# A change to a kernel

A Trainium2 kernel in Tile. Each change is traced through the code before it is run; then its result is given, and at the end why.

## The inputs

From the reference program:

~~~python
kernel_name = 'mk_conv_preact_d4_conv_nhwc192_1dd14b'
~~~

The reference program's inputs, by name, type and shape:

~~~text
x: float32 [8, 56, 56, 192]
L0_conv_p_w: float32 [576, 192]
L0_conv_p_b: float32 [576]
L0_conv_q_w: float32 [576, 192]
L0_conv_q_b: float32 [576]
L0_conv_v_w: float32 [576, 192]
L0_conv_v_b: float32 [576]
L0_conv_o_w: float32 [192, 576]
L0_conv_o_b: float32 [192]
L0_conv_slope: float32 [1, 576]
L0_conv_t1_w0: float32 [32, 1]
L0_conv_t1_b0: float32 [32]
L0_conv_t1_ws: float32 [3, 32, 32]
L0_conv_t1_bs: float32 [3, 32]
L0_conv_t1_wo: float32 [576, 32]
L0_conv_t1_bo: float32 [576]
L0_conv_t2_w0: float32 [32, 1]
L0_conv_t2_b0: float32 [32]
L0_conv_t2_ws: float32 [3, 32, 32]
L0_conv_t2_bs: float32 [3, 32]
L0_conv_t2_wo: float32 [576, 32]
L0_conv_t2_bo: float32 [576]
L1_conv_gamma: float32 [192]
L1_conv_beta: float32 [192]
L1_conv_w_qkv: float32 [192, 576]
L1_conv_b_qkv: float32 [576]
L1_conv_rel_table: float32 [169, 6]
L1_conv_w_proj: float32 [192, 192]
L1_conv_b_proj: float32 [192]
L1_conv_mask_matrix: float32 [64, 49, 49]
L2_conv_W_in: float32 [192, 384]
L2_conv_b_in: float32 [384]
L2_conv_conv_w: float32 [384, 1, 3, 3]
L2_conv_ln_g: float32 [384]
L2_conv_ln_b: float32 [384]
L2_conv_W_out: float32 [384, 192]
L2_conv_b_out: float32 [192]
L3_conv_dw_kernel: float32 [7, 7, 1, 192]
L3_conv_dw_bias: float32 [192]
L3_conv_ln_gamma: float32 [192]
L3_conv_ln_beta: float32 [192]
L3_conv_w0: float32 [192, 768]
L3_conv_b0: float32 [768]
L3_conv_w1: float32 [768, 192]
L3_conv_b1: float32 [192]
L3_conv_gamma: float32 [192]
~~~

## The kernel

This version passes the check below. Parts that the changes do not touch are left out, as marked.

~~~python
from contextlib import ExitStack
import numpy as np
import concourse.bass as bass
import concourse.tile as tile
from concourse import mybir
from concourse.masks import make_identity
from concourse._compat import with_exitstack
F32 = mybir.dt.float32
AF = mybir.ActivationFunctionType
ALU = mybir.AluOpType
AX = mybir.AxisListType
PSUM = bass.MemoryType.PSUM
DRAM = bass.MemoryType.DRAM
B, H, W, C = 8, 56, 56, 192
NT = H * W
HC = 96
TT = 392
NTT = NT // TT
D1 = 576
DCH = [(0, 128), (128, 128), (256, 128), (384, 128), (512, 64)]
NSUB = D1 // 64
PASSES = [((0, 1), (0, 1, 2, 3)), ((2, 3), (4, 5, 6, 7)), ((4,), (8,))]
DPERM = [128 * c + 32 * (s % 4) + i for cs, ss in PASSES[:2] for s in ss for c in cs for i in range(32)]
DPERM += range(512, D1)
HEADS, HD, WN = 6, 32, 49
PW, GW = 64 + WN, 4 * (64 + WN)
XR = 12 * GW + 64 - WN
CPERM = [6 * (q // 2) + 2 * j + q % 2 for j in range(3) for q in range(64)]
_CHANNELS = {
# ... lines 30 to 35 left out
IN_ORDER = {mybir.EngineType.PE, mybir.EngineType.Activation, mybir.EngineType.DVE}
C2 = 384
EXP = 768
NPAIR = H // 2
NB = NPAIR + 3
WS = 64
QR = 56 * 64
OP = 2 * WS
BAND = 4 * OP
BL = BAND + OP
CG = 16
# ... lines 47 to 50 left out
NH = NT // 2
NTH = NH // TT
PH = NPAIR // 2
_VECS = [
# ... lines 55 to 60 left out
VOFF = {}
NV = 0
# ... lines 63 to 65 left out
def _reversed(ap):
    dims = [list(d) for d in ap.ap]
    step, num = dims[-1]
    return bass.AP(ap.tensor, ap.offset + (num - 1) * step, dims[:-1] + [[-step, num]])
@with_exitstack
def kernel_body(ctx: ExitStack, tc: tile.TileContext, a: dict, out: bass.AP):
    nc = tc.nc
    nimg = a["x"].shape[0]
    const = ctx.enter_context(tc.tile_pool(name="const", bufs=1))
    dram = ctx.enter_context(tc.tile_pool(name="dram", bufs=1, space=DRAM))
    def load_halves(pool, src, name):
        t = pool.tile([128, 3, NH], F32, name=name)
        for s in range(2):
            nc.sync.dma_start(
                t[64 * s:64 * s + 64], src.rearrange("(j p) n -> p j n", p=64)[:, :, s * NH:(s + 1) * NH]
            )
        return t
    def resident(name, eng=nc.sync, pool=const):
        t = pool.tile(list(a[name].shape), F32, name=name + "_sb", bufs=1)
        eng.dma_start(t, a[name])
        return t
    vecs = resident("vecs")
    gmath = resident("gmath")
    def vec(name, i=0, rows=128):
        o = VOFF[name] + i
        return vecs[0:rows, o:o + 1]
    ident = const.tile([128, 128], F32, name="ident")
    make_identity(nc, ident)
    eps5 = const.tile([128, 1], F32, name="eps5")
    nc.gpsimd.memset(eps5, 1e-5)
    eps6 = const.tile([128, 1], F32, name="eps6")
    nc.gpsimd.memset(eps6, 1e-6)
    lsb = const.tile([128, 3], F32, name="lsb")
# ... lines 99 to 101 left out
    coef = [dram.tile([NSUB, 111, 64], F32, name=f"coef{i}") for i in range(2)]
    none = dram.tile([QR], F32, name="none")
    left, right = (dram.tile([(nimg * W + 64) * NSUB, QR], F32, name=n) for n in ("left", "right"))
    qv_row = lambda b, s: (b * NSUB + s) * W
    toep_row = lambda s: nimg * NSUB * W + 64 * s
    x1 = [dram.tile([C, NT], F32, name=f"x1_{b}") for b in range(nimg)]
    bmask = dram.tile([8, 128, 3 * 4 * 2 * WN], F32, name="bmask")
    wgd = dram.tile([128, 3, 3 * C], F32, name="wgd")
    zd = [dram.tile([OP, C, NB], F32, name=f"zd{b}") for b in range(nimg)]
    yd = [dram.tile([OP, C, NPAIR], F32, name=f"yd{b}") for b in range(nimg)]
    x2 = [dram.tile([C, NT], F32, name=f"x2_{b}") for b in range(nimg)]
    pd = [dram.tile([128, C2, P2], F32, name=f"pd{b}") for b in range(nimg)]
    md = [dram.tile([2 * W, C2, NPAIR], F32, name=f"md{b}") for b in range(nimg)]
    xd = [dram.tile([128, 3, NH], F32, name=f"xd{b}") for b in range(nimg)]
    def gn_piece(st, x, t):
        for j in range(3):
            nc.vector.bn_stats(st[:, j, t], x[:, j, bass.ts(t, TT)])
    def gn_aggregate(st, mv):
        nc.vector.bn_aggr(mv, st.rearrange("p j t s -> p (j t s)"))
    def gn_finish(mv, sc, sh, pool, psum, ptag):
        n = mv.shape[1]
        def over_groups(v, name):
            if ptag == "mm":
                ps = psum.tile([128, 512], F32, name=name, tag="mm", bufs=3)
            elif ptag == "y":
                ps = psum.tile([128, TT], F32, name=name, tag="y")
            elif ptag == "gn":
                ps = psum.tile([128, 3], F32, name=name, tag="gn", bufs=1)
            else:
                ps = psum.tile([128, 2, 512], F32, name=name, tag=ptag)[:, 0]
            nc.tensor.matmul(ps[:, 0:n], gmath, v, start=True, stop=True)
            return ps[:, 0:n]
        mean = pool.tile([128, n], F32, name="gh_mean")
        nc.vector.tensor_copy(mean, over_groups(mv[:, :, 0], "gh_m"))
        d = pool.tile([128, n], F32, name="gh_d")
# ... lines 137 to 143 left out
    def run(steps):
        for _ in steps:
            pass
    def ln_pieces(st, yl, ns):
        for n in ns:
            nc.vector.bn_stats(st[:, n], yl[:, :, n])
    def ln_var(st, nch, pool):
        P, _, n, _ = st.shape
        new = lambda name: pool.tile([P, 2, PH], F32, name=name)[:, :, 0:n]
        mean, d, var = new("ln_mean"), new("ln_d"), new("ln_var")
        nc.vector.tensor_tensor(mean, st[:, :, :, 1], st[:, :, :, 4], ALU.add)
        nc.vector.tensor_tensor(d, st[:, :, :, 1], st[:, :, :, 4], ALU.subtract)
        nc.vector.tensor_tensor(d, d, d, ALU.mult)
        nc.vector.tensor_tensor(var, st[:, :, :, 2], st[:, :, :, 5], ALU.add)
        nc.vector.tensor_scalar(var, var, 1.0 / nch, None, ALU.mult)
        nc.vector.scalar_tensor_tensor(var, d, 0.25, var, ALU.mult, ALU.add)
        return mean, var
    def ln_rows(mean, var, eps, pool):
        P, _, n = var.shape
        new = lambda name: pool.tile([P, 2, PH], F32, name=name)[:, :, 0:n]
        rs, mr = new("ln_rs"), new("ln_mr")
        nc.scalar.activation(rs, var, AF.Sqrt, bias=eps[0:P])
        nc.vector.reciprocal(rs, rs)
        nc.vector.scalar_tensor_tensor(mr, mean, -0.5, rs, ALU.mult, ALU.mult)
        return rs, mr
    def in_halves(st):
        return st.rearrange("p (s n) k -> p s n k", s=2)
    def toeplitz_rows(psum, pool, rows):
        pos = pool.tile([32, 111], F32, name="pos", bufs=1)
        nc.scalar.dma_start(pos, a["pos"])
        wsT = pool.tile([32, 2, 3, 32], F32, name="wsT", bufs=1)
        nc.scalar.dma_start(wsT, a["wsT"])
        woT = pool.tile([32, 2, D1], F32, name="woT", bufs=1)
        nc.scalar.dma_start(woT, a["woT"])
        so = VOFF["slope"]
        pw = pool.tile([128, 5, 56], F32, name="pw", bufs=1)
# ... lines 180 to 191 left out
        dec = pool.tile([128, 5, 111], F32, name="dec", bufs=1)
# ... lines 193 to 195 left out
        for i in range(2):
            m = f"m{i + 1}_"
            h = pool.tile([32, 111], F32, name=f"h{i}")
# ... lines 199 to 201 left out
        for l in range(3):
            yield
            for i in range(2):
                ps = psum.tile([128, 2, 512], F32, name="hps", tag="qv")
                nc.tensor.matmul(ps[0:32, 0, 0:111], wsT[:, i, l, :], hs[i], start=True, stop=True)
                hs[i] = pool.tile([32, 111], F32, name=f"h{i}")
# ... lines 208 to 210 left out
        cts = [pool.tile([111, D1], F32, name=f"ct{i}", bufs=1) for i in range(2)]
        for c, (d0, M) in enumerate(DCH):
            yield
            cos = []
            for i in range(2):
                ps = psum.tile([128, 2, 512], F32, name="aps", tag="qv")
                nc.tensor.matmul(ps[0:M, 0, 0:111], woT[:, i, d0:d0 + M], hs[i], start=True, stop=True)
                co = pool.tile([128, 111], F32, name=f"co{i}")
# ... lines 219 to 223 left out
            for i in range(2):
                ps = psum.tile([128, 2, 512], F32, name="cps0", tag="qv")
# ... lines 226 to 229 left out
        zero = pool.tile([128, QR // 128], F32, name="zero", bufs=1)
        nc.gpsimd.memset(zero, 0.0)
        nc.scalar.dma_start(none.rearrange("(p n) -> p n", p=128), zero)
        parts = [z[toep_row(0):].rearrange("(s k) n -> k s n", k=64) for z in (left, right)]
        def row(i, w0):
            nc.sync.dma_start(
                parts[i][w0], coef[i][:, 55 - w0:111 - w0].rearrange("s l d -> s (l d)")
            )
        def zeros(i, k):
            nc.sync.dma_start(parts[i][k], none.partition_broadcast(NSUB))
        rows += [lambda i=i, k=k: zeros(i, k) for i in range(2) for k in range(W, 64)]
        rows += [lambda i=i, w0=w0: row(i, w0) for i in range(2) for w0 in range(W)]
    def build_bias_mask(psum, pool, masks):
        rev = pool.tile([WN, WN], F32, name="rev", bufs=1)
        nc.gpsimd.dma_start(rev, a["rev49"])
        raw = pool.tile([WN, HEADS, WN], F32, name="raw", bufs=1)
        tab = a["rel"]
        for i in range(7):
            for h in range(HEADS):
                nc.gpsimd.dma_start(
                    raw[7 * i:7 * i + 7, h].rearrange("p (i j) -> p i j", i=7),
                    bass.AP(tab.tensor, tab.offset + 13 * i + 169 * h, [[1, 7], [13, 7], [1, 7]]),
                )
        yield
        bt = pool.tile([128, HEADS, WN], F32, name="bt", bufs=1)
        nc.vector.memset(bt, 0.0)
        bp = psum.tile([128, 2, 512], F32, name="bp", tag="qv")[0:WN, 0, 0:HEADS * WN]
        nc.tensor.matmul(bp, rev, raw.rearrange("p h m -> p (h m)"), start=True, stop=True)
        for r in range(2):
            nc.vector.tensor_copy(bt[64 * r:64 * r + WN].rearrange("p h m -> p (h m)"), bp)
        mask = a["mask"].rearrange("(g q r) n m -> g r n q m", q=4, r=2)
        mks = []
        def load(g):
            mk = pool.tile([128, 4, WN], F32, name="mk")
            nc.gpsimd.memset(mk, 0.0)
            for r in range(2):
                nc.gpsimd.dma_start(mk[64 * r:64 * r + WN], mask[g, r])
            mks.append(mk)
        def add(g):
            bm = pool.tile([128, 3, 2, 2, 2, WN], F32, name="bmt", bufs=1)
            for h in range(HEADS):
                nc.vector.tensor_tensor(
                    bm[:, h % 3, h // 3], mks[g].rearrange("p (z y) m -> p y z m", z=2),
                    bt[:, h:h + 1].unsqueeze(1).to_broadcast([128, 2, 2, WN]), ALU.add,
                )
            nc.gpsimd.dma_start(bmask[g], bm.rearrange("p a b y z m -> p (a b y z m)"))
        load(0)
        masks += [lambda g=g: (load(g + 1) if g < 7 else None, add(g)) for g in range(8)]
    def layer0_load(b, pool):
        x = pool.tile([128, 3, NH], F32, name="x0")
        nc.gpsimd.dma_start(x, a["x"][b])
        return x
    def layer0_in(b, x, pool, psum):
        sc, sh = scsh[:, 0, b:b + 1], scsh[:, 1, b:b + 1]
        st = pool.tile([128, 3, NTH, 6], F32, name="gh_st")
        for t in range(NTH):
            for j in range(3):
                nc.vector.bn_stats(st[:, j, t], x[:, j, bass.ts(t, TT)])
                yield
        mv = pool.tile([128, 2], F32, name="gh_mv")
# ... lines 290 to 292 left out
        of = [psum.tile([128, 2, 512], F32, name=n, tag="qv")[:, 0, 0:1] for n in ("gh_m", )]
        nc.tensor.matmul(of[0], gmath, mv[:, 0:1], start=True, stop=True)
        mean, d = (pool.tile([128, 1], F32, name=n) for n in ("gh_mean", "gh_d"))
# ... lines 296 to 301 left out
        of.append(psum.tile([128, 2, 512], F32, name="gh_v", tag="qv")[:, 0, 0:1])
# ... lines 303 to 307 left out
        for t in range(NTH):
            xs = x[:, :, bass.ts(t, TT)]
            (nc.gpsimd if b else nc.vector).tensor_scalar(xs, xs, sc, sh, ALU.mult, ALU.add)
            if t < 2:
                yield
    def layer0_qv(b, x, pool, psum, w_qv, b_qv, between):
        lv, rv = (
            z[qv_row(b, 0):qv_row(b, 0) + NSUB * W].rearrange("(s h) (w d) -> s h w d", h=W, d=64) for z in (left, right)
        )
        later = []
        def multiply(i, s0, s1, acts):
            n = 64 * (s1 - s0)
            for s in range(2):
                eng = (nc.vector, nc.gpsimd)[s]
                eng.tensor_tensor(acts[s][:, 0, 0:n], acts[s][:, 0, 0:n], acts[s][:, 1, 0:n], ALU.mult)
            for s in range(2):
                h0 = H // 2 * s + 2 * i
                qv = acts[s][:, 0, 0:n].rearrange("t (s d) -> t s d", d=64)
                nc.sync.dma_start(lv[s0:s1, h0:h0 + 2].rearrange("s h w d -> (h w) s d"), qv)
                for r in range(2):
                    nc.sync.dma_start(rv[s0:s1, :, h0 + r].rearrange("s w d -> w s d"), qv[r * W:(r + 1) * W])
        for i in range(PH):
            for at, (s0, s1) in enumerate(((0, 5), (5, NSUB))):
                n = 64 * (s1 - s0)
                ps = [psum.tile([2 * W, 2, 512], F32, name=f"qv{s}", tag="qv") for s in range(2)]
                for which in range(2):
                    for j in range(3):
                        for s in range(2):
                            nc.tensor.matmul(
                                ps[s][:, which, 0:n], x[64 * s:64 * s + 64, j, bass.ts(i, 2 * W)],
                                w_qv[64 * s:64 * s + 64, j, which, 64 * s0:64 * s1], start=(j == 0), stop=(j == 2),
                            )
                acts = [pool.tile([2 * W, 2, 320], F32, name="act", bufs=14) for _ in range(2)]
                for s in range(2):
                    nc.vector.tensor_tensor(
                        acts[s][:, :, 0:n], ps[s][:, :, 0:n], b_qv[:, :, 64 * s0:64 * s1], ALU.add
                    )
                for s in range(2):
                    nc.scalar.activation(acts[s][:, :, 0:n], acts[s][:, :, 0:n], AF.Silu)
                for step in later:
                    step()
                later = [lambda now=(i, s0, s1, acts): multiply(*now)]
                for step in between[2 * i + at]:
                    step()
        later[0]()
    def layer0_block(b, s, raws):
        raw = [raws.tile([128, QR], F32, name=n) for n in ("lt", "rt")]
        rows_qv, rows_t = qv_row(b, s), toep_row(s)
        for t, z, even, odd in ((raw[0], left, rows_t, rows_qv), (raw[1], right, rows_qv, rows_t)):
            one = z[even:even + 64]
            nc.sync.dma_start(
                t, bass.AP(one.tensor, one.offset, [[QR, 64], [(odd - even) * QR, 2], [1, QR]]),
            )
        return raw
    def layer0_operand(copy, raw, name, bufs, d0, nu, pool):
        c = pool.tile([128, 2, 8, W], F32, name=name, bufs=bufs)
        copy(c[:, 0:nu], raw.rearrange("p (w u d) -> p u d w", u=nu, d=64 // nu)[:, :, d0:d0 + 8])
        return c
    def layer0_products(op, nu, lc, rc):
        for i in range(8):
            for u in range(nu):
                nc.tensor.matmul(op[64 * u:64 * u + W, i, :], lc[:, u, i], rc[:, u, i], start=True, stop=True)
    def layer0_gate(g, chunks, o, x, xn, pool, psum, w_p, w_o):
        for t in range(NTH):
            ts = bass.ts(t, TT)
            gated = []
            for u, c in enumerate(chunks):
                d0, M = DCH[c]
                ps = psum.tile([128, 2, 512], F32, name="pj", bufs=1)
# ... lines 377 to 382 left out
                pp = pool.tile([128, 2, TT], F32, name=f"pp{u}", bufs=1)
                nc.scalar.activation(pp[0:M], ps[0:M, :, 0:TT], AF.Silu, bias=vec("p_b", c, M))
                ot = psum.tile([128, 2, 512], F32, name="ot", bufs=1)
# ... lines 386 to 395 left out
            for j in range(3):
                y = psum.tile([128, TT], F32, name="y")
# ... lines 398 to 409 left out
    def layer0_gate_last(c, o, x, xn, st, pool, psum, w_p, w_o):
        d0, M = DCH[c]
        for t in range(0, NTH, 2):
            ps = psum.tile([128, 2, 512], F32, name="pj", bufs=1)
            for j in range(3):
                for s in range(2):
                    for u in range(2):
                        nc.tensor.matmul(
                            ps[64 * u:64 * u + 64, s, 0:TT], w_p[64 * s:64 * s + 64, j, d0:d0 + M],
                            xn[64 * s:64 * s + 64, j, bass.ts(t + u, TT)], start=(j == 0), stop=(j == 2),
                        )
            pp = pool.tile([128, 2, TT], F32, name="pp0", bufs=1)
            nc.scalar.activation(pp, ps[:, :, 0:TT], AF.Silu, bias=vec("p_b", c))
            ot = psum.tile([128, 2, 512], F32, name="ot", bufs=1)
# ... lines 424 to 430 left out
            for j in range(3):
                if j == 0:
                    ys = [psum.tile([128, TT], F32, name="y") for _ in range(2)]
                else:
                    both = psum.tile([128, 2, 512], F32, name="yl", tag=("pj", "ot")[j - 1], bufs=1)
# ... lines 436 to 442 left out
                if j == 0:
                    for u in range(2):
                        xs = x[:, j, bass.ts(t + u, TT)]
                        nc.vector.tensor_tensor(xs, xs, ys[u], ALU.add)
                else:
# ... lines 448 to 452 left out
    def layer0_mix(pool, raws, psum, ops, w_p, w_o, loaded):
        def load(b):
            x = pool.tile([128, 3, NH], F32, name="x0")
            nc.sync.dma_start(x, a["x"][b])
            return x
        def normed(b, x):
            xn = pool.tile([128, 3, NH], F32, name="xn0", bufs=1)
            nc.vector.tensor_scalar(xn, x, scsh[:, 0, b:b + 1], scsh[:, 1, b:b + 1], ALU.mult, ALU.add)
            return xn
        def store(b, x):
            for s in range(2):
                nc.sync.dma_start(
                    x1[b].rearrange("(j p) n -> p j n", p=64)[:, :, s * NH:(s + 1) * NH], x[64 * s:64 * s + 64]
                )
# ... lines 467 to 473 left out
        def right_operand():
            i = len(rcs)
            if i < len(todo):
                b, s, d0, nu = todo[i]
                blocks.append(layer0_block(b, s, raws) if d0 == 0 else blocks[-1])
                rcs.append(layer0_operand(copies[i % 2], blocks[i][1], "rc", 3, d0, nu, pool))
        def left_operand():
            i = len(lcs)
            if i < len(todo):
                lcs.append(layer0_operand(nc.gpsimd.tensor_copy, blocks[i][0], "lc", 2, *todo[i][2:], pool))
# ... lines 484 to 487 left out
        for b in range(nimg):
            for g, (chunks, subs) in enumerate(PASSES):
# ... lines 490 to 492 left out
                def between():
                    done[0] += 1
                    while done[1] * groups < left_over * done[0]:
                        next(gate, None)
                        done[1] += 1
                o = pool.tile([120, H, 128], F32, name="o")
                if not x:
                    x.append(load(0))
                for at in range(0, 64 // nu * len(subs), 8):
                    right_operand()
                    layer0_products(ops[n % 2], nu, lcs[n], rcs[n])
                    left_operand()
                    part = 64 * (nu - 1) + W
                    if g < 2:
                        copies[n % 2](o[0:part, :, at:at + 8], ops[n % 2][0:part].rearrange("p d h -> p h d"))
                    else:
                        two = o[0:part, 0:H // 2].rearrange("p (q i) (u d) -> p q u i d", i=7, u=2)
                        copies[n % 2](
                            two[:, :, :, :, at:at + 8],
                            ops[n % 2][0:part].rearrange("p d (q u i) -> p q u i d", u=2, i=7),
                        )
# ... lines 514 to 527 left out
                if g == 2:
                    st = pool.tile([128, 3, NTH, 6], F32, name="gh_st")
# ... lines 530 to 538 left out
    def layer1_weights(pool, psum):
        w_qkv = resident("w_qkv", nc.gpsimd, pool)
        w_proj = resident("w_proj", nc.gpsimd, pool)
        ones2 = pool.tile([128, 128], F32, name="ones2", bufs=1)
# ... lines 543 to 546 left out
        bv = pool.tile([HC, 2], F32, name="bv", bufs=1)
        for which, t in ((0, bq), (2, bv)):
            ps = psum.tile([128, 2, 512], F32, name="bias", tag="qv")[:, 0]
# ... lines 550 to 559 left out
        ps = psum.tile([128, 2, 512], F32, name="bias", tag="qv")[:, 0]
# ... lines 561 to 572 left out
        for which in range(3):
            yield
            cs = slice(which * C, (which + 1) * C)
            ps = psum.tile([128, 2, 512], F32, name="wmean", tag="qv")[:, 0, 0:C]
# ... lines 577 to 581 left out
        nc.gpsimd.dma_start(wgd, w_qkv)
    def rolled(dram_image, tile_image, g, store, queues=(nc.sync,)):
        d = dram_image.rearrange("(j p) (h w) -> p j h w", p=64, w=W)
        g0 = 7 * g
        for s, rows in ((0, ((g0, g0 + 7),)), (1, ((21, 25), (25, 28)) if g == 3 else ((g0, g0 + 7),))):
            for h0, h1 in rows:
                r0 = (28 * s + h0 + 3) % H
                sb, dr = tile_image[64 * s:64 * s + 64, :, h0:h1], d[:, :, r0:r0 + h1 - h0]
                eng = queues[s % len(queues)]
                eng.dma_start(dr, sb) if store else eng.dma_start(sb, dr)
    def layer1_image(pool):
        return pool.tile([128, 3, H // 2, W], F32, name="x1")
    def in_slots(xr, at):
        v = xr[:, at:at + GW]
        dims = [list(d) for d in v.ap]
        return bass.AP(v.tensor, v.offset, [dims[0], [PW, 4], [64, 2], [1, WN]])
    def in_pairs(z):
        return z.rearrange("p (k z t) -> p k z t", z=2, t=WN)
    def layer1_norm(b, x, pool, psum, consts, first=False):
        ones32, sel = consts[4:]
        xr = pool.tile([128, XR], F32, name="xr")
# ... lines 603 to 606 left out
        rs = pool.tile([128, TT], F32, name="rs1", bufs=1)
        msq = pool.tile([128, TT], F32, name="msq", bufs=1)
# ... lines 609 to 628 left out
        def squares(g, sq):
            for z in range(2):
                src = blocks[:, g].rearrange("p c (k n) -> p c k n", n=PW)[:, :, :, 64 * z:64 * z + WN]
                nc.scalar.activation(
                    sq[:, z].rearrange("p c (k t) -> p c k t", t=WN), src, AF.Square
                )
                yield
        def finish(rows):
            nc.vector.tensor_scalar(rs[rows], rs[rows], 0.0, 1e-5, ALU.max, ALU.add)
            yield
            nc.scalar.activation(rs[rows], rs[rows], AF.Sqrt)
            yield
            nc.vector.reciprocal(rs[rows], rs[rows])
            yield
        def scaled(g):
            bp = psum.tile([128, 512], F32, name="rstd", tag="mm", bufs=3)[:, 0:TT]
            nc.tensor.matmul(bp, sel[32 * g:32 * g + 32], rs[32 * g:32 * g + 32], start=True, stop=True)
            for z in range(2):
                xs = blocks[:, g].rearrange("p c (k n) -> p c k n", n=PW)[:, :, :, 64 * z:64 * z + WN]
                by = bp[:, 4 * WN * z:4 * WN * (z + 1)].rearrange("p (k t) -> p k t", t=WN)
                by = by.unsqueeze(1).to_broadcast([128, 3, 4, WN])
                nc.vector.tensor_tensor(xs, xs, by, ALU.mult)
        for g0, n in ((0, 1), (1, 1), (2, 2)) if first else ((0, 2), (2, 2)):
            sqs = []
            for g in range(g0, g0 + n):
                yield from windows(g)
                sqs.append(pool.tile([128, 2, 3, 4 * WN], F32, name="sq", bufs=2))
                yield from squares(g, sqs[-1])
            ps = psum.tile([128, 512], F32, name="stat", tag="mm", bufs=3)
# ... lines 658 to 687 left out
    def layer1_scores(g, xr, pool, psum, S, es, consts):
        wg, bq = consts[0:2]
        qk = [pool.tile([HC, 2, 2, TT], F32, name=f"qk{s}", bufs=1) for s in range(2)]
        v = [pool.tile([128, 4, C], F32, name=f"v{s}") for s in range(2)]
        def project(which, m):
            ps = [psum.tile([128, 512], F32, name="qk_ps", tag="mm", bufs=3)[0:HC, 0:TT] for s in range(2)]
# ... lines 694 to 707 left out
        def values(k0):
            ps = [psum.tile([128, 512], F32, name="v_ps", tag="mm", bufs=3)[:, 0:2 * C] for s in range(2)]
# ... lines 710 to 724 left out
        def scores(s):
            bm = pool.tile([128, 24, WN], F32, name="bm")
            nc.sync.dma_start(bm.rearrange("p a b -> p (a b)"), bmask[4 * s + g])
            for y, hh, r, p, z in np.ndindex(2, 2, 3, 2, 2):
                at = WN * (2 * (2 * y + p) + z)
                nc.tensor.matmul(
                    S[64 * p:64 * p + WN, 8 * r + 4 * hh + 2 * y + z, 0:WN],
                    qk[s][32 * r:32 * r + 32, 0, hh, at:at + WN], qk[s][32 * r:32 * r + 32, 1, hh, at:at + WN],
                    start=True, stop=True,
                )
            ev = es[g % 2][s][:, :, 0:WN]
            nc.vector.tensor_tensor(ev, S[:, :, 0:WN], bm, ALU.add)
            mx = pool.tile([128, 24], F32, name="mx")
            nc.vector.tensor_reduce(mx, ev, AX.X, ALU.max)
            nc.gpsimd.tensor_tensor(ev, ev, mx.unsqueeze(2).to_broadcast([128, 24, WN]), ALU.subtract)
        def exponents(s):
            ev = es[g % 2][s][:, :, 0:WN]
            nc.scalar.activation(ev, ev, AF.Exp)
        def shares(s):
            ev = es[g % 2][s][:, :, 0:WN]
            sm = pool.tile([128, 24], F32, name="sm")
            nc.vector.tensor_reduce(sm, ev, AX.X, ALU.add)
            nc.vector.reciprocal(sm, sm)
            nc.gpsimd.tensor_tensor(ev, ev, sm.unsqueeze(2).to_broadcast([128, 24, WN]), ALU.mult)
        each = lambda f: [lambda s=s: f(s) for s in range(2)]
        return v, dict(
            Q=[lambda which=which, m=m: project(which, m) for which in range(2) for m in range(2)],
            V=[lambda k0=k0: values(k0) for k0 in (0, 2)], E=each(scores),
        ), dict(X=each(exponents), Y=each(shares))
    def layer1_mix(g, x, v, pool, psum, es, consts, st):
        w_proj, bpr = consts[2:4]
        ets = [pool.tile([128, 12, 128], F32, name="et") for _ in range(2)]
        oa = [pool.tile([HC, 2, TT], F32, name=f"oa{s}", bufs=1) for s in range(2)]
        def turn(s, i):
            e, et = es[g % 2][s], ets[s]
            tp = psum.tile([128, 512], F32, name="et_ps", tag="et", bufs=2)
            for k in range(4):
                at = 8 * i + 2 * k
                nc.tensor.transpose(
                    tp[:, 128 * k:128 * k + 128], e[:, at:at + 2].rearrange("p a b -> p (a b)"), ident
                )
            dst = et[:, 4 * i:4 * i + 4].rearrange("p a b -> p (a b)")
# ... lines 767 to 770 left out
        def mix(s):
            et = ets[s]
            po = [psum.tile([128, 512], F32, name="po", tag="et", bufs=2)[0:HC, 0:TT] for _ in range(2)]
# ... lines 774 to 788 left out
        def project(j):
            ps = psum.tile([128, 512], F32, name="pr", tag="mm", bufs=3)[:, 0:TT]
# ... lines 791 to 801 left out
        def statistics(j):
            nc.vector.bn_stats(st[:, j, g], x[:, j, 7 * g:7 * g + 7].rearrange("p h w -> p (h w)"))
        return dict(
            T=[lambda s=s, i=i: turn(s, i) for s in range(2) for i in range(3)],
            P=[lambda s=s: mix(s) for s in range(2)], R=[lambda j=j: project(j) for j in range(3)],
        ), [lambda j=j: statistics(j) for j in range(3)]
    def layer2_image(b, xpool, queue):
        x = xpool.tile([128, 3, R2, W], F32, name="x2")
        nc.gpsimd.memset(x[0:64, :, 0], 0.0)
        nc.gpsimd.memset(x[64:128, :, R2 - 3:R2], 0.0)
        src = x2[b].rearrange("(j p) (h w) -> p j h w", p=64, w=W)
        queue.dma_start(x[0:64, :, 1:R2], src[:, :, 0:R2 - 1])
        queue.dma_start(x[64:128, :, 0:R2 - 3], src[:, :, R2 - 1:H])
        return x
    def layer2_scale(b, x, pool):
        sc, sh = scsh2[:, 0, b:b + 1], scsh2[:, 1, b:b + 1]
        xn = pool.tile([128, 3, R2, 64], F32, name="xn2")
        nc.gpsimd.memset(xn[:, :, :, W:64], 0.0)
        tc.keep_in_program_order(nc.vector.tensor_scalar(xn[:, :, :, 0:W], x, sc, sh, ALU.mult, ALU.add))
        nc.gpsimd.memset(xn[0:64, :, 0, 0:W], 0.0)
        nc.gpsimd.memset(xn[64:128, :, R2 - 3:R2, 0:W], 0.0)
        return xn
    def layer2_in(b, xn, pool, psum, w_in, b_in, halfway):
        pt = pool.tile([128, C2, P2], F32, name="pt")
        nh = R2 // 2
        for i in range(nh):
            ns = 2 if i + nh < P2 else 1
            ps = psum.tile([128, 2, 512], F32, name="pin")
# ... lines 830 to 836 left out
            dims = [list(z) for z in pt.ap]
            dst = bass.AP(pt.tensor, pt.offset + i, [dims[0], [nh, ns], [P2, C2]])
            nc.vector.tensor_tensor(dst, ps[:, 0:ns, 0:C2], b_in[:, v, 0:ns], ALU.add)
            if i == nh // 2:
                halfway()
        n = CG2 if b + 1 == nimg else 0
        if n:
            nc.sync.dma_start(pd[b][:, 0:n], pt[:, 0:n])
        nc.sync.dma_start(pd[b][:, n:C2], pt[:, n:C2])
    def layer2_mix(first):
        band = a["band2"]
        with ExitStack() as st:
            pool = st.enter_context(tc.tile_pool(reuse_waits="tile", name="mx", bufs=2))
            psum = st.enter_context(tc.tile_pool(reuse_waits="tile", name="mxp", bufs=2, space=PSUM))
            ema = resident("ema", nc.gpsimd, pool)
            NG = nimg * NPAIR
            dec = pool.tile([128, CG2 * nimg, NPAIR], F32, name="dec2", bufs=1)
# ... lines 854 to 856 left out
            def load(g):
                cs = slice(g * CG2, (g + 1) * CG2)
                wt = pool.tile([128, CG2, 256], F32, name="wt2")
                src = bass.AP(band.tensor, band.offset + g * CG2 * BL2, [[1, 128], [BL2, CG2], [1, 256]])
                n, queues = (CG2, (nc.sync,)) if g else (4, (nc.sync, nc.gpsimd, nc.scalar))
                nc.sync.dma_start(wt[:, 0:n], src[:, 0:n])
                zc = pool.tile([128, nimg, CG2, P2], F32, name="zc2")
                for b in range(nimg):
                    queues[b % len(queues)].dma_start(zc[:, b], pd[b][:, cs])
                if n < CG2:
                    nc.sync.dma_start(wt[:, n:CG2], src[:, n:CG2])
                return wt, zc
            def front(c4, wt, zc):
                ps = psum.tile([128, 2, 512], F32, name="cv2")
# ... lines 871 to 877 left out
                loc, rows, sums = (
                    pool.tile([128, 4 * NG], F32, name=z, bufs=n) for z, n in (("loc", 6), ("rows", 3), ("sums", 6))
# ... lines 880 to 894 left out
            def back(c4, yc, loc, sums):
                ps = psum.tile([2 * W, 2, 512], F32, name="mx2")
# ... lines 897 to 911 left out
            for g in range(n + 1):
                if g + 1 < n:
                    loaded.append(load(g + 1))
                yc = pool.tile([2 * W, nimg, CG2, NPAIR], F32, name="yc2") if g else None
# ... lines 916 to 926 left out
    def layer2_load(b, pool):
        ml = pool.tile([2 * W, C2, NPAIR], F32, name="ml", bufs=1)
        nc.sync.dma_start(ml, md[b])
        return ml
    def layer2_scaled(k, s, ml, rs, mr, n, pool):
        yt = pool.tile([2 * W, 4, C2], F32, name="yt2")
        for i in range(min(4, PH - 4 * k)):
            z, scale, shift = ml[:, :, PH * s + 4 * k + i], rs[:, s, n + i:n + i + 1], mr[:, s, n + i:n + i + 1]
            if i % 2 == 0:
                nc.vector.tensor_scalar(yt[:, i], z, scale, shift, ALU.mult, ALU.add)
            else:
                nc.scalar.activation(yt[:, i], z, AF.Identity, bias=shift, scale=scale)
        return yt
    def layer2_turned(k, s, yt, y, psum):
        nn = min(4, PH - 4 * k)
        for m in range(3):
            tp = psum.tile([128, 4, 2 * W], F32, name="tp2")
            for i in range(nn):
                nc.tensor.transpose(tp[:, i], yt[:, i, 128 * m:128 * m + 128], ident[0:2 * W, 0:2 * W])
            nc.scalar.activation(
                y[:, m, s, 0:2 * W * nn], tp[:, 0:nn].rearrange("p i n -> p (i n)"), AF.Identity,
                bias=vec("be2", m), scale=vec("g2", m),
            )
    def layer2_out(k, j, y, x, psum, w_out):
        n0 = 4 * k
        nt = 2 * W * min(4, PH - n0)
        ps = psum.tile([128, 512], F32, name="po2")
        for m in range(3):
            for s in range(2):
                nc.tensor.matmul(
                    ps[64 * s:64 * s + 64, 0:nt], w_out[:, m, 64 * j:64 * j + 64], y[:, m, s, 0:nt],
                    start=(m == 0), stop=(m == 2),
                )
        xs = x[:, j, 2 * W * n0:2 * W * n0 + nt]
        nc.vector.scalar_tensor_tensor(xs, ps[:, 0:nt], vec("b_out", j), xs, ALU.add, ALU.add)
    def layer3_in(b, x, zp, pool, psum):
        sc = pool.tile([128, 1], F32, name="sc3")
        sh = pool.tile([128, 1], F32, name="sh3")
        st = pool.tile([128, 3, NTH, 6], F32, name="gh_st")
        mv = pool.tile([128, 1, 2], F32, name="gh_mv")
# ... lines 967 to 981 left out
        for j in range(3):
            zt = pool.tile([OP, 64, NB], F32, name="zt")
            nc.gpsimd.memset(zt[:, :, 0:1], 0.0)
            nc.gpsimd.memset(zt[:, :, NB - 1:NB], 0.0)
            for m0 in range(0, PH + 1, 4):
                yield
                tp = psum.tile([OP, 4, 2, 64], F32, name="zps")
# ... lines 989 to 1002 left out
    def convolve(first, dwb):
        band = a["band"]
        with ExitStack() as st:
            pool = st.enter_context(tc.tile_pool(reuse_waits="tile", name="cv", bufs=2))
            psum = st.enter_context(tc.tile_pool(reuse_waits="tile", name="cvp", bufs=3, space=PSUM))
            for g in range(C // CG):
                cs = slice(g * CG, g * CG + CG)
                wt = pool.tile([OP, CG, BAND], F32, name="wt")
# ... lines 1011 to 1013 left out
                zc = pool.tile([OP, nimg, CG, NB], F32, name="zc")
# ... lines 1015 to 1018 left out
                yc = pool.tile([OP, nimg, CG, NPAIR], F32, name="yc")
                for c4 in range(0, CG, 4):
                    ps = psum.tile([OP, 2, 512], F32, name="cps")
# ... lines 1022 to 1041 left out
    def layer3_load(b, pool):
        yl = pool.tile([OP, C, NPAIR], F32, name="yl")
        nc.sync.dma_start(yl, yd[b])
        return yl
    def add_bias(y, dwb):
        nc.gpsimd.tensor_tensor(y, y, dwb.unsqueeze(2).to_broadcast(list(y.shape)), ALU.add)
    def layer3_image(b, pool):
        x = pool.tile([128, 3, NH], F32, name="x3")
        nc.sync.dma_start(x, xd[b])
        return x
    def layer3_norm(yl, pool, psum, dwb):
        y = pool.tile([128, 3, NH], F32, name="y3")
        yield y
        st = pool.tile([OP, NPAIR, 6], F32, name="ln_st")
# ... lines 1056 to 1065 left out
        def scaled(i0):
            yt = pool.tile([OP, 4, 3, 2, 64], F32, name="yt3")
            for i in range(min(4, PH - i0)):
                for s in range(2):
                    k = i if first else i0 + i
                    nc.vector.tensor_scalar(
                        yt[:, i, :, s], yl[:, :, PH * s + i0 + i].rearrange("p (j c) -> p j c", j=3),
                        rs[:, s, k:k + 1], mr[:, s, k:k + 1], ALU.mult, ALU.add,
                    )
            return yt
        ready = None
        for i0 in range(0, PH + 4, 4):
# ... lines 1078 to 1084 left out
            if ready is not None:
                i1 = i0 - 4
                ni = min(4, PH - i1)
                for j in range(3):
                    tp = psum.tile([128, 4, OP], F32, name="tp3")
# ... lines 1090 to 1102 left out
    def layer3_out(b, y, x, pool, psum, between):
        for t in range(NTH):
            ts = bass.ts(t, TT)
            hid = pool.tile([128, 6, 2, TT], F32, name="hid")
            for m in range(6):
                ps = psum.tile([128, 2, 512], F32, name="ph")
# ... lines 1109 to 1117 left out
            for j in range(3):
                ps = psum.tile([128, TT], F32, name="po3")
# ... lines 1120 to 1125 left out
                z = pool.tile([128, TT], F32, name="z3")
# ... lines 1127 to 1134 left out
    scsh, scsh1, scsh2 = (const.tile([128, 2, nimg], F32, name=n) for n in ("scsh", "scsh1", "scsh2"))
    mv1, mv2 = (const.tile([128, nimg, 2], F32, name=n) for n in ("mv1", "mv2"))
    bq, bpr = (const.tile([p, n], F32, name=z) for p, n, z in ((HC, 2, "bq"), (128, 3, "bpr")))
    raws = ExitStack()
    blocks = raws.enter_context(tc.tile_pool(reuse_waits="tile", name="raws", bufs=2, side="right"))
    with ExitStack() as st:
        pool = st.enter_context(tc.tile_pool(reuse_waits="tile", name="qv", bufs=2))
        psum = st.enter_context(tc.tile_pool(reuse_waits="tile", name="qvp", bufs=4, space=PSUM))
        w_qv = resident("w_qv", nc.scalar, pool)
        b_qv = pool.tile([2 * W, 2, D1], F32, name="b_qv", bufs=1)
        nc.scalar.dma_start(b_qv.rearrange("p a d -> p (a d)"), a["b_qv"].partition_broadcast(2 * W))
        tz = st.enter_context(tc.tile_pool(reuse_waits="tile", name="tz", bufs=2))
# ... lines 1147 to 1156 left out
        def pop(todo, n=1):
            for _ in range(min(n, len(todo))):
                todo.pop(0)()
# ... lines 1160 to 1183 left out
    with ExitStack() as st:
        pool = st.enter_context(tc.tile_pool(reuse_waits="tile", name="mix", bufs=2))
        psum = st.enter_context(tc.tile_pool(reuse_waits="tile", name="mixp", bufs=2, space=PSUM))
        w_p = resident("w_p", nc.gpsimd, pool)
        w_o = resident("w_o", nc.gpsimd, pool)
        ops = [psum.tile([128, 8, H], F32, name=f"op{k}", bufs=1) for k in range(2)]
# ... lines 1190 to 1192 left out
        def loaded():
            raws.close()
            xpool = images.enter_context(tc.tile_pool(reuse_waits="tile", name="l1x", bufs=3, side="right"))
            x.append(xpool)
            for _ in range(-nimg % 3):
                xpool.tile([128, 3, H // 2, W], F32, name="x1")
            x.append(layer1_image(xpool))
            for g in range(4):
                rolled(x1[0], x[-1], g, False, (nc.sync, nc.gpsimd))
        layer0_mix(pool, blocks, psum, ops, w_p, w_o, loaded)
    with ExitStack() as st:
        pool = st.enter_context(tc.tile_pool(reuse_waits="tile", name="l1", bufs=2))
        psum = st.enter_context(tc.tile_pool(reuse_waits="tile", name="l1p", bufs=1, space=PSUM))
        wg = pool.tile([128, 3, 3 * C], F32, name="wg", bufs=1)
        nc.scalar.dma_start(wg, wgd)
        w_proj = resident("w_proj", nc.scalar, pool)
        ones32 = pool.tile([128, 32], F32, name="ones32", bufs=1)
        sel = pool.tile([128, 128], F32, name="sel", bufs=1)
# ... lines 1211 to 1218 left out
        S = psum.tile([128, 24, 64], F32, name="S")
        es = [[pool.tile([128, 24, 64], F32, name=f"e{k}{s}", bufs=1) for s in range(2)] for k in range(2)]
# ... lines 1221 to 1241 left out
        for b in range(nimg):
            gn.append(pool.tile([128, 3, NTH, 6], F32, name="gh_st"))
# ... lines 1244 to 1277 left out
    with ExitStack() as st:
        xpool = st.enter_context(tc.tile_pool(reuse_waits="tile", name="l2x", bufs=2, side="right"))
        pool = st.enter_context(tc.tile_pool(reuse_waits="tile", name="l2i", bufs=2))
        psum = st.enter_context(tc.tile_pool(reuse_waits="tile", name="l2ip", bufs=4, space=PSUM))
# ... lines 1282 to 1288 left out
            def halfway():
                if b + 1 < nimg:
                    xn.append(layer2_scale(b + 1, x[b + 1], pool))
# ... lines 1292 to 1294 left out
    with ExitStack() as st:
        mpool = st.enter_context(tc.tile_pool(reuse_waits="tile", name="l2m", bufs=1, side="right"))
        ml = [mpool.tile([2 * W, C2, NPAIR], F32, name="ml")]
        layer2_mix(ml[0])
        pool = st.enter_context(tc.tile_pool(reuse_waits="tile", name="l2o", bufs=2))
        psum = st.enter_context(tc.tile_pool(reuse_waits="tile", name="l2op", bufs=2, space=PSUM))
        w_out = resident("w_out", nc.gpsimd, pool)
        zp = pool.tile([128, 3, H // 2 + 2, WS], F32, name="zp", bufs=1)
# ... lines 1303 to 1307 left out
        stat = lambda: pool.tile([2 * W, NPAIR, 6], F32, name="ln_st")
        rows, own, steps, ready, y = [None], stat(), iter(()), None, None
        def scaled(b, k, s):
            if b:
                return layer2_scaled(k, s, ml[b], *rows[0], 4 * k, pool)
            if s == 0:
                ns = slice(4 * k, min(4 * k + 4, PH))
                ln_pieces(own, ml[0], [PH * r + n for r in range(2) for n in range(ns.start, ns.stop)])
                rows[0] = ln_rows(*ln_var(in_halves(own)[:, :, ns], C2, pool), eps5, pool)
            return layer2_scaled(k, s, ml[0], *rows[0], 0, pool)
        groups = [(b, k) for b in range(nimg) for k in range(4)]
        for n in range(-1, len(groups)):
# ... lines 1320 to 1327 left out
            y_next = pool.tile([128, 3, 2, 8 * W], F32, name="y2") if after else None
# ... lines 1329 to 1350 left out
    with ExitStack() as st:
        lpool = st.enter_context(tc.tile_pool(reuse_waits="tile", name="l3y", bufs=2, side="right"))
        dwb = lpool.tile([OP, C], F32, name="dwb", bufs=1)
        nc.gpsimd.dma_start(dwb, a["dw_b"].partition_broadcast(OP))
        yl = [lpool.tile([OP, C, NPAIR], F32, name="yl")]
        convolve(yl[0], dwb)
        pool = st.enter_context(tc.tile_pool(reuse_waits="tile", name="l3o", bufs=2))
        psum = st.enter_context(tc.tile_pool(reuse_waits="tile", name="l3op", bufs=2, space=PSUM))
# ... lines 1359 to 1367 left out
        def between():
            next(own, None)
            next(steps, None)
# ... lines 1371 to 1379 left out
def _lay_out(inp):
# ... lines 1381 to 1383 left out
    def cols(v, p, n):
        o = np.zeros((128, n), np.float32)
        v = np.concatenate([v, np.zeros(p * n - v.size, np.float32)])
        o[:p] = v.reshape(n, p).T
        return o
    def both(v):
        return np.tile(v.reshape(3, 64).T, (2, 1))
# ... lines 1391 to 1413 left out
    at = 127 - (64 * np.arange(2)[:, None] + np.arange(W))
# ... lines 1415 to 1431 left out
    twice = lambda w: np.tile(w.reshape((3, 64) + w.shape[1:]).swapaxes(0, 1), (2,) + (1,) * w.ndim)
# ... lines 1433 to 1452 left out
def kernel(**inputs):
# ... lines 1454 to 1458 left out
    for name, v in laid.items():
        arrays[f"in_{name}_dram"] = v
        args[name] = nc.dram_tensor(f"in_{name}_dram", v.shape, F32, kind="ExternalInput").ap()
    out = nc.dram_tensor("out_0_dram", (B, C, NT), F32, kind="ExternalOutput").ap()
# ... lines 1463 to 1468 left out
~~~

## The check

Each version is built for the chip and then run in the instruction-level simulator with its race detector on. The run must end, and the outputs must be finite and agree with the reference within bounds. A version can fail by a data race, a semaphore race, a deadlock, NaN or inf, wrong values, a read of memory that it has not written, or a refusal by the build. The simulator fills memory that was never written with NaN and refuses most reads of bytes that still belong to an earlier tile. Tile gives a tile its slot at its first write; tiles of one tag take their slots in the order in which the code first writes them, while other ready work may be reordered; a deadlock over slots is found when the kernel is built. The race detector takes semaphore waits and drains, with what follows from them, as order. Queue order serves between TensorE's matmuls and transposes, except in the row-tile case below; on another engine it does not order a compute instruction's write after an earlier compute instruction's read, whatever the distance. It also counts as data races, when nothing orders them, two engines on one PSUM bank and 32-partition quadrant, reads included; two matmuls from different row tiles of one tiling mode into one bank and quadrant; and two Pool instructions in which different Q7 cores both read or both write the same 16 partitions, the cores being counted from each operand's start partition. A wait on an engine's compute instruction covers its earlier compute instructions. Most reads of SBUF or PSUM bytes last written under another tensor's name are refused, padding included.

## Change 1, to the kernel above

~~~diff
--- before.py
+++ after.py
@@ -324,8 +324,12 @@
                 h0 = H // 2 * s + 2 * i
                 qv = acts[s][:, 0, 0:n].rearrange("t (s d) -> t s d", d=64)
                 nc.sync.dma_start(lv[s0:s1, h0:h0 + 2].rearrange("s h w d -> (h w) s d"), qv)
+                kept = range(s0 + s0 % 2, s1, 2)
                 for r in range(2):
-                    nc.sync.dma_start(rv[s0:s1, :, h0 + r].rearrange("s w d -> w s d"), qv[r * W:(r + 1) * W])
+                    nc.sync.dma_start(
+                        rv[kept[0]:kept[-1] + 1:2, :, h0 + r].rearrange("s w d -> w s d"),
+                        qv[r * W:(r + 1) * W, kept[0] - s0:kept[-1] + 1 - s0:2],
+                    )
         for i in range(PH):
             for at, (s0, s1) in enumerate(((0, 5), (5, NSUB))):
                 n = 64 * (s1 - s0)
@@ -353,10 +357,17 @@
     def layer0_block(b, s, raws):
         raw = [raws.tile([128, QR], F32, name=n) for n in ("lt", "rt")]
         rows_qv, rows_t = qv_row(b, s), toep_row(s)
-        for t, z, even, odd in ((raw[0], left, rows_t, rows_qv), (raw[1], right, rows_qv, rows_t)):
+        for t, z, even, odd in ((raw[0], left, rows_t, rows_qv), (raw[1], right, rows_qv, rows_t))[0:2 - s % 2]:
             one = z[even:even + 64]
             nc.sync.dma_start(
                 t, bass.AP(one.tensor, one.offset, [[QR, 64], [(odd - even) * QR, 2], [1, QR]]),
+            )
+        if s % 2:
+            one = left[rows_qv:rows_qv + W]
+            nc.sync.dma_start(raw[1][1:128:2], right[rows_t:rows_t + 64])
+            nc.sync.dma_start(
+                raw[1][0:128:2].rearrange("w (h d) -> w h d", d=64),
+                bass.AP(one.tensor, one.offset, [[64, 64], [QR, H], [1, 64]]),
             )
         return raw
     def layer0_operand(copy, raw, name, bufs, d0, nu, pool):
~~~

### Trace

1. The diff, hunk by hunk.
   - `multiply` in `layer0_qv`: adds `kept = range(s0 + s0 % 2, s1, 2)`. The two stores into `rv` (a view of the DRAM tile `right`) now cover only the subblocks in `kept`, and the source `qv` gets a matching stride of 2. The store into `lv` stays.
   - `layer0_block`, loop: the tuple is cut by `[0:2 - s % 2]`, so for odd `s` only `raw[0]` is loaded there.
   - `layer0_block`, new branch for odd `s`: two DMAs fill `raw[1]`. Odd partitions come from `right[rows_t:rows_t + 64]`, and even partitions come from `left` through a hand-built pattern.
   - No PSUM bank, pool tag or tile shape changes. `lt` and `rt` keep their tags and their [128, 3584] shape.

2. Indices of the narrowed store.
   - For (s0, s1) = (0, 5), `kept` is 0, 2, 4. The destination slice is 0:5:2 and the source slice is 0:5:2, three entries each.
   - For (5, 9), `kept` is range(6, 9, 2), which is 6, 8. The destination is 6:9:2 and the source is 1:4:2, so entries 1 and 3 of a 4-entry view, which are s = 6 and 8.
   - Both sides have shape [56, n, 64] and the pairing is right. The bound `kept[-1] + 1 - s0` is 5 and 4, inside the counts 5 and 4. This closes.

3. Which bytes of `right` are now written?
   - Image rows of `right` are `qv_row(b, s) + w`, 56 rows per subblock. Before, `rv[s0:s1, ...]` wrote all nine subblocks.
   - Now only s = 0, 2, 4, 6, 8 are stored. Rows of s = 1, 3, 5, 7 get nothing from `multiply`.
   - The other printed writer of `right` goes through `parts`, which starts at `toep_row(0)` = 8·9·56 = 4032. Image rows are 0 to 4031, so it does not reach them.
   - For b = 0, rows 56..111 (s = 1) of `right` therefore have no printed writer.

4. The new odd branch: does it avoid those rows?
   - For b = 0, s = 1, `rows_qv` = 56 and `rows_t` = 4096. `right[4096:4160]` is the Toeplitz block of s = 1, written by `row` for w0 0..55 and by `zeros` for k 56..63.
   - The even partitions take `left` at offset 56·3584 + 64·w + 3584·h + d. That is `left` row h, column (w, d), and the old `right` row w, column (h, d) held the same value. The transpose is right for w < 56.
   - For w = 56..63 the column offset is 3584 + 64·(w − 56), so the read moves to row h + 1, columns 0..7 of w. At h = 55 it reads the first row of the next subblock.
   - `left` is still written for all s. The largest odd s is 7, so at b = 7 the next subblock is s = 8, which is inside the image rows. These surplus values are finite and inside the tensor. This closes.

5. Is the destination of the new DMAs legal?
   - `raw[1][1:128:2]` and `raw[1][0:128:2]` have 64 partitions each, with dim 0 stepping two partitions. The later dims `h d` stay inside the partition row.
   - The Trainium skill's DMA page says the generator takes the partition from dim 0 only. Here no later dim moves partitions. The compute-engine rule of a one-row step does not bind a DMA.
   - Descriptors: runs of 64 fp32 are 256 B, 64·56 = 3584 runs over 16 engines, 224 each. The DMA page's limit is 65,535.
   - The two DMAs write disjoint partitions that together cover 0..127. This closes.

6. The even branch, b = 0, s = 0.
   - Slice `[0:2]` keeps both loads. For `raw[1]`: `even` = `rows_qv` = 0 and `odd` = `rows_t` = 4032.
   - Pattern `[[QR, 64], [(odd - even) * QR, 2], [1, QR]]`: SBUF partition 2k takes `right` row k, for k = 0..63, and partition 2k + 1 takes row 4032 + k.
   - Subblock 0 has only rows 0..55. Rows 56..63 are rows 0..7 of subblock 1. They land on partitions 112, 114, ..., 126.
   - Who writes rows 56..63 of `right` in this version? By step 3, nobody on the printed lines. Before the change the store of s = 1 wrote them.

7. The same overlap on other trips.
   - s = 2 reads rows 112..175. Rows 168..175 belong to s = 3, not written. s = 4 and 6 reach into 5 and 7 the same way.
   - s = 8, b = 0: the surplus rows 504..511 belong to b = 1, s = 0, which is written.
   - s = 8, b = 7: the surplus rows are 4032..4039, Toeplitz rows, written.
   - So s = 0, 2, 4, 6 of every image are affected.

8. Do the surplus partitions matter?
   - The left counterpart on partition 2k is `left` row `rows_t + k`. For k = 56..63 `zeros(0, k)` made it zero, so finite surplus values were cancelled in the sum.
   - `layer0_operand` copies `raw` over all 128 partitions into `rc`. `layer0_products` runs `lc[:, u, i], rc[:, u, i]` over all 128, with no cut at 112.
   - Never-written memory is filled with NaN, and 0 · NaN is NaN. Partition 112 of `rc` holds an entire never-written row, so all 56 moving columns carry NaN and every element of `op` becomes NaN.

9. Could unseen lines fill those rows? Lines 1147 to 1156, 1160 to 1183 and parts of `layer0_mix` are left out. The diff alters none of them, and the previous code had no need of a second writer there, since `multiply` stored every row. The order of `todo` is left out too, but any order meets an even s.

10. Ordering of the new accesses. The odd-s read of `left` uses rows written by the same `lv` stores that `raw[0]` already reads. They go through a DRAM tile whose accesses Tile tracks, and the hand-built pattern is on `one.tensor`, like the existing one. No new race is visible.

11. Weighing. The odd path is sound. The even path, unchanged in text, still loads eight rows past its subblock, and those rows have lost their writer. That is certain on every schedule. The rows carry the fill of NaN through the copy into the first products, so NaN on the way is the expected report. A refusal naming the never-written read is the nearest alternative.

Verdict before the run: it produces NaN or inf (chance of passing: 4 in 100).

### Result

The version produced NaN or inf.

~~~text
NonfiniteError: right_79 has 28672 nan elements, 6.25%
~~~

## Trying a fix

Step 6 found it: `right` rows 56 to 63 lost their writer. The 28672 NaN elements of `right_79` are 8 rows of QR = 3584, 6.25% of the 128-row load. A repair must give `raw[1]` partitions 112 to 127 written, finite bytes; the Toeplitz ones must stay zero.

~~~diff
--- before.py
+++ after.py
@@ -360,7 +360,10 @@
         for t, z, even, odd in ((raw[0], left, rows_t, rows_qv), (raw[1], right, rows_qv, rows_t))[0:2 - s % 2]:
             one = z[even:even + 64]
+            n = 64 if z is left else W
             nc.sync.dma_start(
-                t, bass.AP(one.tensor, one.offset, [[QR, 64], [(odd - even) * QR, 2], [1, QR]]),
+                t[0:2 * n], bass.AP(one.tensor, one.offset, [[QR, n], [(odd - even) * QR, 2], [1, QR]]),
             )
+            if n < 64:
+                nc.sync.dma_start(t[2 * n:128], none.partition_broadcast(128 - 2 * n))
         if s % 2:
             one = left[rows_qv:rows_qv + W]
~~~

For even s the load from `right` now stops at its own 56 image rows, and `none` zeroes partitions 112 to 127. Toeplitz rows 56 to 63 were zero already, and the even surplus meets zeros on the left. Odd s keeps the change's path. The risks are the 56 by 2 source against 112 partitions, the wait on `none`, and a second fault in the strided odd-s loads, which may not have run yet. Chance of passing: 82 in 100.

The patched version passed the check.

The run confirms that a load from `right` that stops at its 56 image rows, with `none` zeroing the surplus partitions, ends the refusal; it was not run on a chip. The patch cures the fault and keeps the narrowed store, five of nine subblocks. It costs a second DMA per even block, s = 8 included, whose surplus rows were already written. "A repair must give" is too strong: loads, copies and products all cut at partition 112 would never use those bytes. The odd-s loads ran here, but not tested alone.

## Why change 1 failed

The rule that decides is the checker's: memory never written is NaN, even where its product would be with zero. Before the change, `rv[s0:s1, ...]` stored all nine subblocks, so the eight surplus rows of the loads for s = 0, 2, 4 and 6 had a writer. On a chip, finite leftovers would be multiplied by zero and vanish, while leftover NaN or inf would spoil the sum (not run).

The trace in hindsight. Steps 3, 6 and 7 decided it. Step 8 is false where it says "every element of `op` becomes NaN": `layer0_products` writes only `op[64 * u:64 * u + W]`, so partitions 64u + 56 to 64u + 63 are not written. The path in step 11, "through the copy into the first products", was not needed: the count and percentage fit the load's own 128 rows, so the check likely stopped there. The result settles step 9's doubt for the load that was stopped: no left-out line had filled its surplus rows. The odd branch of steps 4 and 5 is supported by the patched version, which keeps it and passed.

To carry over. When a change stops writing some blocks of a DRAM buffer, recount every load that reaches them, also one that reads past its own block, as a 64-row read of 56-row blocks does, and find who still writes each row it reads, even if the product is with zero.
